# A change to a kernel

A Trainium2 kernel in raw Bass. Each change is traced through the code before it is run; then its result is given, and at the end why.

## The inputs

From the reference program:

~~~python
kernel_name = 'mk_cond_resid_d4_seqx_r8_c07b4d'
~~~

The reference program's inputs, by name, type and shape:

~~~text
x: float32 [32, 32, 256]
itok_B_1_198: int32 [32]
itok_B_0_6: int32 [32]
itok_Bx257_0_4111: int32 [32, 257]
itok_B_37_3939: int32 [32]
itok_B_0_15: int32 [32]
L0_cond_weights: float32 [200, 32, 32]
L1_cond_W: float32 [256, 256]
L1_cond_A: float32 [8, 16, 256]
L1_cond_Bm: float32 [8, 256, 16]
L1_cond_scalings: float32 [8]
L2_cond_Wq: float32 [256, 256]
L2_cond_Wk: float32 [128, 256]
L2_cond_Wv: float32 [128, 256]
L2_cond_Wo: float32 [256, 256]
L2_cond_q_norm_scale: float32 [32]
L2_cond_k_norm_scale: float32 [32]
L2_cond_k_blocks: float32 [4112, 4, 16, 32]
L2_cond_v_blocks: float32 [4112, 4, 16, 32]
L3_cond_W: float32 [16, 256, 256]
L3_cond_b: float32 [16, 256]
~~~

## The kernel

This version passes the check below. Parts that the changes do not touch are left out, as marked.

~~~python
from contextlib import ExitStack
import numpy as np
import concourse.bass as bass
from concourse import mybir
from concourse.alu_op_type import AluOpType as ALU
ACT = mybir.ActivationFunctionType
AX = mybir.AxisListType
F32 = mybir.dt.float32
BF16 = mybir.dt.bfloat16
I32 = mybir.dt.int32
P = 128
B, T, D = 32, 32, 256
KC = D // P
B4 = P // T
NT = B // B4
H, G, HD = 8, 4, 32
GS = H // G
KV = G * HD
BLOCK, WINDOW, NBLK = 16, 128, 257
SLOTS = 257
NPOOL = 16 * NBLK
SCALE = float(D) ** -0.5
EPS = 1e-6
THETA = 10000.0
ADAPTERS, RANK = 8, 16
EXPERTS = 16
WB = 11
KEYS = WB * BLOCK
KB = KEYS - P
BP, BT_ = P // BLOCK, WB - P // BLOCK
NU = 3
SEQS = (11, 11, 10)
PU = tuple(s * WB for s in SEQS)
UCOL = (0, PU[0], PU[0] + PU[1])
FLAT = B * WB
UNIT_OF = [b // SEQS[0] for b in range(B)]
NW = 3
NWI = B * NW
ROWS = NWI * BLOCK
NONE = 2000
PAIRS = B // 2
NE = 16
LAST = WINDOW + BLOCK - 2
BIG = 1e30
TWO_PI_HI = 6.28125
TWO_PI_MID = 0.0019350051879882812
TWO_PI_LO = 2 * np.pi - TWO_PI_HI - TWO_PI_MID
ROUND = 12582912.0
PI_SAFE = 3.1415925
EARLY = ("unit_seq", "unit_blk", "unit_row", "wr_seq", "wr_blk", "wr_row", "in_tile", "quad", "inv")
# ... lines 51 to 88 left out
def program(nc, x, cond, adapter_idx, table, kv_lens, expert_ids, W0, W1, A1, B1, s1, Wq, Wk, Wv, Wo, q_norm, k_norm,
# ... lines 90 to 92 left out
    def sb(name, shape, dt=F32):
        return ctx.enter_context(nc.sbuf_tensor(name, shape, dt))
    def sem(name):
        return ctx.enter_context(nc.semaphore(name))
    with ctx:
        wr_rows = nc.dram_tensor("wr_rows", [ROWS, 2 * KV], F32).ap()
        wr_blocks = wr_rows.rearrange("(p o) c -> p (o c)", o=BLOCK)
        kv_rows = nc.dram_tensor("kv_rows", [NU, P, BLOCK * 2 * KV], F32).ap()
        mask_rows = nc.dram_tensor("mask_rows", [P, KEYS + LAST], BF16).ap()
        cst = sb("cst", [P, cols.width])
        def C(name, parts=P, a=0, b=None):
            lo, hi = cols.at[name]
            return cst[0:parts, lo + a:(hi if b is None else lo + b)]
        ident = C("ident")
        ones = sb("ones", [P, P])
        eps = sb("eps", [P, 1])
        warm = sb("warm", [P, 2])
        natQ = sb("natQ", [P, 2 * 4 * D])
        nat = natQ[:, :].rearrange("p (c m d) -> p c m d", c=2, m=4)
        QT = natQ[:, :].rearrange("p (n b c) -> p n b c", n=NT, b=B4)
        natA = sb("natA", [P, D])
        natB = sb("natB", [P, KC, P])
        AT = sb("AT", [P, KC, P])
        BT = sb("BT", [P, D])
        WoT = sb("WoT", [P, GS, D])
        BKV = natA
# ... lines 119 to 134 left out
        S = kvn_m[:, 0:2 * 4 * KEYS].rearrange("p (i u j r) -> p i u j r", i=2, u=2, j=2)
# ... lines 136 to 140 left out
        PTA = x1_m[:, 0:2 * 4 * P].rearrange("p (i j u r) -> p i j u r", i=2, j=2, u=2)
        PTB = x1_m[:, 2 * 4 * P:2 * 4 * P + 2 * 2 * P].rearrange("p (i u r) -> p i u r", i=2, u=2)
# ... lines 143 to 145 left out
        be = [xaT[:, n * D:(n + 1) * D] for n in range(4)] + [natA[:, :], natB[:, :, :].rearrange("p c o -> p (c o)"),
                                                              AT[:, :, :].rearrange("p c o -> p (c o)"), BT[:, :]]
# ... lines 148 to 160 left out
        CH = BLOCK * 2 * KV
        blkp = [sb(f"blkp{u}", [P, CH]) for u in range(NU)]
        by_o = [t[:, :].rearrange("p (o k c) -> p o k c", o=BLOCK, k=2) for t in blkp]
        blkw = blkp[2]
        We = lambda b: blkp[(0, 2)[b % NE // 8]][:, (b % 8) * KC * D:(b % 8 + 1) * KC * D].rearrange("p (c o) -> p c o", c=KC)
        We4 = lambda g: blkp[(0, 2)[g % B4 // 2]][:, g % 2 * B4 * KC * D:(g % 2 + 1) * B4 * KC * D] \
            .rearrange("p (b c o) -> p b c o", b=B4, c=KC)
        kt_m = sb("kt_m", [P, B * KEYS])
        vm_m = sb("vm_m", [P, B * P])
        vt_m = sb("vt_m", [P, B * P])
        KT = kt_m[:, :].rearrange("p (b r) -> p b r", b=B)
        Vm = vm_m[:, :].rearrange("p (b c) -> p b c", b=B)
        Vt = vt_m[:, :].rearrange("p (b i c) -> p b i c", b=PAIRS, i=2)
        RAW = BLOCK * KV
        mask_m = sb("mask_m", [P, B * KEYS // 2])
        mask = mask_m[:, :].bitcast(BF16).rearrange("p (b r) -> p b r", b=B)
# ... lines 177 to 212 left out
        eid_i = sb("eid_i", [P, NT], I32)
# ... lines 214 to 220 left out
        bank = [ctx.enter_context(nc.psum_tensor(f"bank{i}", [P, 512], F32)) for i in range(8)]
# ... lines 222 to 231 left out
        s_perm = {i: sem(f"blocks_permuted{i[0]}{i[1]}") for i in raw}
# ... lines 233 to 239 left out
        s_l0, s_x1A = sem("mix_done"), sem("x1_kept")
# ... lines 241 to 244 left out
        s_an, s_ar, s_tr, s_rt = sem("angles_ready"), sem("angles_reduced"), sem("trig_ready"), sem("rotation_ready")
        s_kss, s_krt, s_qss, s_qrt, s_nstep, s_kready, s_qready = (sem(n) for n in (
            "k_sums_ready", "k_roots_ready", "q_sums_ready", "q_roots_ready", "norm_step", "k_ready", "q_ready"))
        s_span, s_spanm, s_spanw, s_shift, s_mask = (sem(n) for n in (
            "span_squared", "span_mask_ready", "span_mask_written", "shifts_ready", "masks_loaded"))
        s_vz = sem("v_tails_zeroed")
        s_vo, s_v = [sem(f"values_out{u}") for u in range(NU)], [sem(f"values_back{u}") for u in range(NU)]
        s_kt, s_ktk = sem("k_turned"), sem("k_turned_kept")
# ... lines 253 to 255 left out
        s_wo, s_x3, s_l3, s_res = sem("wo_done"), sem("x3_kept"), sem("layer3_done"), sem("result_ready")
        s_we = [sem(f"experts_loaded{i}") for i in range(NE // B4)]
        s_wx = sem("residual_added")
        s_be = [sem(f"expert_bias_loaded{i}") for i in range(2)]
        s_out = [sem(f"output_written{i}") for i in range(2)]
        turned_mix = xaT[0:T, :].rearrange("c (d n q) -> c n q d", n=NT, q=B4)
        mix_part = lambda h, q: (mix[T * q:T * q + T, 4 * h:4 * h + 4, T * q:T * q + T], turned_mix[:, 4 * h:4 * h + 4, q, :])
# ... lines 263 to 266 left out
        def permutation(i):
            u, kv = i
            n = P if u < NU else NWI
            dst = blkp[u] if u < NU else blkw
            return dst[0:n, :].rearrange("p (o k g d) -> p k g o d", o=BLOCK, k=2, g=G)[:, kv, :, :, :], \
                raw[i][0:n, :].rearrange("p (g o d) -> p g o d", g=G, o=BLOCK)
        MIX_DVE, MIX_ACT = ((0, 0), (0, 1), (0, 2), (1, 0), (1, 1)), ((0, 3), (1, 2), (1, 3))
        KT_BANK = (3, 4, 0, 7, 3, 4, 7, 0, 7, 0, 7, 7)
        KT_FREE = (0, 0, 0, 0, 1, 2, 4, 3, 7, 8, 9, 11)
        Q_BANK = (1, 2, 1, 2)
        QT_BANK = (5, 6)
        QT_STEP = {1: 4, 2: 5, 3: 6, 4: 7}
        KT_STEP = {0: (6, 7), 1: (8, 9), 2: (10,), 3: (11,)}
        L1_BANK = (5, 6)
        TURN, PV, PROJECT, LAYER3 = 1, 2, 4, 4
        ADD_X, KEEP_O, KEEP_X3, RESULT = 3, 4, 5, 6
# ... lines 283 to 288 left out
        def _(sp):
# ... lines 290 to 301 left out
            sp.dma_start(adp_i[:, :], adapter_idx.partition_broadcast(P)).then_inc(s_adp, 16)
            sp.dma_start(scal[:, :], s1.unsqueeze(1).broadcast_to([ADAPTERS, RANK])).then_inc(s_adp, 16)
            sp.dma_start(ids_i[:, :], expert_ids.partition_broadcast(P)).then_inc(s_ids, 16)
            for j, w in enumerate((q_norm, k_norm)):
                sp.dma_start(ns[:, j, 0, :], w.partition_broadcast(P)).then_inc(s_norms, 16)
            sp.dma_start(nat[:, :, 1, :], Wq.rearrange("(c p) d -> p c d", p=P)).then_inc(s_qw, 16)
            sp.dma_start(nat[:, :, 3, :], Wo.rearrange("(c p) d -> p c d", p=P)).then_inc(s_wo_l, 16)
            sp.wait_ge(s_spanm, 1)
            sp.dma_start(mask_rows, span_m[:, :]).then_inc(s_spanw, 16)
            sp.wait_ge(s_spanw, 16)
            sp.wait_ge(s_shift, 1)
            def load_mask(b):
                x = sp.value_load(shift_i[0:1, b:b + 1], min_val=0, max_val=LAST)
                sp.dma_start(mask[:, b, :], mask_rows[:, bass.ds(x, KEYS)]).then_inc(s_mask, 16)
            for b in range(8):
                load_mask(b)
            for kv in range(2):
                sp.wait_ge(s_perm[NU, kv], 1)
            sp.dma_start(wr_blocks, blkw[0:NWI, :]).then_inc(s_base, 16)
            for b in range(8, B):
                load_mask(b)
            sp.wait_ge(s_ids, 16)
            def expert(b):
                if b < NE:
                    if b % 8 == 0:
                        u = (0, 2)[b // 8]
                        sp.wait_ge(s_kt, 4 * (u + 1))
                        sp.wait_ge(s_vo[u], 16)
                else:
                    sp.wait_ge(s_l3, (b - NE) // B4 + 1)
                e = sp.value_load(ids_i[0:1, b:b + 1], min_val=0, max_val=EXPERTS - 1)
                sp.dma_start(We(b), W3[bass.ds(e, 1), :, :].rearrange("e (c p) o -> p (e c) o", p=P)) \
                    .then_inc(s_we[b % NE // B4], 16)
            def values_out(u):
                sp.wait_ge(s_patch[u], 16)
                sp.dma_start(kv_rows[u], blkp[u][:, :]).then_inc(s_vo[u], 16)
            def values_back(u):
                sp.wait_ge(s_vo[u], 16)
                if u == 0:
                    sp.wait_ge(s_vz, 2)
                    for i in ((0, 0), (0, 1)):
                        sp.wait_ge(s_perm[i], 1)
                b0, b1 = SEQS[0] * u, SEQS[0] * u + SEQS[u]
                src = kv_rows[u][0:PU[u], :].rearrange("(b j) (o k c) -> (j o) b k c", j=WB, o=BLOCK, k=2)[:, :, 1, :]
                for i in range(2):
                    b = b0 + (b0 + i) % 2
                    main, tail, lo = (KB, 0, KB) if i else (0, P, 0)
                    sp.dma_start(Vm[:, b:b1:2, :], src[main:main + P, b - b0::2, :]).then_inc(s_v[u], 16)
                    sp.dma_start(Vt[lo:lo + KB, b // 2:(b1 - 1 - i) // 2 + 1, i, :], src[tail:tail + KB, b - b0::2, :]).then_inc(s_v[u], 16)
            values_out(0)
            values_back(0)
            values_out(1)
            for b in range(4):
                expert(b)
            values_back(1)
            values_out(2)
            for b in range(4, 8):
                expert(b)
            values_back(2)
            for b in range(8, NE):
                expert(b)
            nxt = NE
# ... lines 364 to 373 left out
        def _(pool):
            ptt = pool.tensor_tensor
            steps = [0]
            def link(ins):
                steps[0] += 1
                ins.then_inc(s_ps, 1)
                pool.wait_ge(s_ps, steps[0])
# ... lines 381 to 387 left out
            def of_tokens(dst, src, add):
                link(ptt(sel8[:, :, :], src.rearrange("p (n b) -> p n b", b=B4), C("quad").unsqueeze(1).broadcast_to([P, NT, B4]), ALU.mult))
                link(ptt(sel8[:, :, 0:2], sel8[:, :, 0:2], sel8[:, :, 2:4], ALU.add))
                link(ptt(dst[:, :].unsqueeze(2), sel8[:, :, 0:1], sel8[:, :, 1:2], ALU.add))
                if add is not None:
                    link(ptt(dst[:, :], dst[:, :], add.broadcast_to([P, NT]), ALU.add))
# ... lines 394 to 396 left out
            ptt(ang[:, :, 0, :], pos[:, :].unsqueeze(2).broadcast_to([P, NT, HD // 2]),
                C("inv").unsqueeze(1).broadcast_to([P, NT, HD // 2]), ALU.mult).then_inc(s_an, 1)
            pool.wait_ge(s_tidx, 1)
            table_1 = table.rearrange("b s -> (b s)").unsqueeze(1)
            for u in (NU, 0, 1, 2):
                n = P
                pool.indirect_dma_start(out=tab_i[0:n, u:u + 1], out_offset=None, in_=table_1,
                                        in_offset=bass.IndirectOffsetOnAxis(ap=tidx_i[0:n, u:u + 1], axis=0)).then_inc(s_tab[u], 16)
            def load_blocks(i):
                u, kv = i
                n = P
                pool.wait_ge(s_tab[u], 16)
                pool.indirect_dma_start(out=raw[i][0:n, :], out_offset=None, in_=(pool_k, pool_v)[kv],
                                        in_offset=bass.IndirectOffsetOnAxis(ap=tab_i[0:n, u:u + 1], axis=0)).then_inc(s_raw[i], 16)
            pool.wait_ge(s_mixt, 1)
            for i in ((NU, 0), (NU, 1), (0, 0), (0, 1), (1, 0), (1, 1)):
                load_blocks(i)
            pool.wait_ge(s_l0, 4)
            load_blocks((2, 0))
            pool.wait_ge(s_vz, 1)
            load_blocks((2, 1))
            pool.wait_ge(s_wo_l, 16)
            for oc in range(KC):
                pool.tensor_copy(wo_s[:, oc, :].rearrange("p (s g d) -> p g s d", s=GS, g=G),
                                 nat[:, oc, 3, :].rearrange("p (g s d) -> p g s d", g=G, s=GS)).then_inc(s_wop, 1)
            pool.wait_ge(s_idf, 1)
            of_tokens(eid, idf[:, :], None)
            pool.sem_inc(s_eid, 1)
            pool.wait_ge(s_rowi, B4)
            pool.wait_ge(s_base, 16)
            for n in range(NT):
                if n % 4 == 0:
                    pool.wait_ge(s_kready, n // 4 + 1)
                    pool.wait_ge(s_vk, n // 4 + 1)
                pool.indirect_dma_start(out=wr_rows, out_offset=bass.IndirectOffsetOnAxis(ap=row_i[:, n:n + 1], axis=0),
                                        in_=kvn[:, n, :], in_offset=None, bounds_check=ROWS - 1, oob_is_err=False).then_inc(s_new, 16)
            pool.wait_ge(s_new, 16 * NT)
            pool.wait_ge(s_pidx, 1)
            for u in range(NU):
                for kv in range(2):
                    pool.wait_ge(s_perm[u, kv], 1)
                pool.indirect_dma_start(out=blkp[u][:, :], out_offset=None, in_=wr_blocks,
                                        in_offset=bass.IndirectOffsetOnAxis(ap=patch_i[:, u:u + 1], axis=0),
                                        bounds_check=NWI - 1, oob_is_err=False).then_inc(s_patch[u], 16)
            pool.wait_ge(s_eidi, 1)
            pool.wait_ge(s_l1, 4)
            for n in range(NT):
                pool.indirect_dma_start(out=be[n], out_offset=None, in_=b3,
                                        in_offset=bass.IndirectOffsetOnAxis(ap=eid_i[:, n:n + 1], axis=0)).then_inc(s_be[n // 4], 16)
            for p in range(PAIRS - 1):
                pool.wait_ge(s_ri, p + 1)
                e_ = pr[:, p % 2, :, :].rearrange("p u r -> p (u r)").rearrange("p (i r) -> p i r", i=4)
                pool.tensor_tensor(e_, e_, ri[:, p % 2, :].unsqueeze(2).broadcast_to([P, 4, KEYS]),
                                   ALU.mult).then_inc(s_pn, 1)
        @block.scalar
        def _(act):
            act.dma_start(cst[:, cols.early:], consts[:, cols.early:]).then_inc(s_cst, 16)
            act.dma_start(nat[:, :, 0, :], W1.rearrange("(c p) d -> p c d", p=P)).then_inc(s_w1, 16)
            act.wait_ge(s_set, 2)
            act.activation(warm[:, 0:1], eps[:, 0:1], ACT.Sin)
            act.wait_ge(s_cst, 16)
            act.activation(span[:, :], C("iota"), ACT.Square, bias=C("half")).then_inc(s_span, 1)
            square = lambda j: bank[j][:, :].rearrange("p (c o) -> p c o", c=2)
            act.wait_ge(s_kvT, 1)
# ... lines 461 to 463 left out
            for h, q in MIX_ACT:
                dst, src = mix_part(h, q)
                act.copy(dst, src).then_inc(s_mixA, 1)
            act.wait_ge(s_w1T, 1)
            act.copy(W1T, square(0)).then_inc(s_w1Tk, 1)
# ... lines 469 to 474 left out
            def keep_x1(h):
                for c in range(KC):
                    act.wait_ge(s_l0, 2 * h + c + 1)
                    act.copy(x1T[:, c, 512 * h:512 * h + 512], bank[(5, 6, 4, 3)[2 * h + c]][:, :]).then_inc(s_x1A, 1)
            def permute(i):
                dst, src = permutation(i)
                act.wait_ge(s_raw[i], 16)
                if i[0] == 2:
                    act.wait_ge(s_base, 16)
                act.copy(dst, src).then_inc(s_perm[i], 1)
            def keep_k(i):
                act.wait_ge(s_kp, i + 1)
                b_ = bank[1 + i][:, :].rearrange("p (t c) -> p t c", t=4)
                if i == 0:
                    act.wait_ge(s_perm[NU, 0], 1)
                act.activation(ksq[:, 4 * i:4 * i + 4, :], b_, ACT.Square).then_inc(s_kk, 1)
                act.copy(kvn[:, 4 * i:4 * i + 4, 0:KV], b_).then_inc(s_kk, 1)
            def keep_v(i):
                act.wait_ge(s_vp, i + 1)
                act.copy(kvn[:, 4 * i:4 * i + 4, KV:2 * KV], bank[3 + i][:, :].rearrange("p (t c) -> p t c", t=4)).then_inc(s_vk, 1)
            def root_k(h):
                act.wait_ge(s_kss, h + 1)
                act.activation(rstdk[:, 4 * h:4 * h + 4, :], ssk[:, 4 * h:4 * h + 4, :], ACT.Sqrt,
                               bias=eps[:, 0:1], scale=1.0 / HD).then_inc(s_krt, 1)
            def keep_qn(t):
                act.wait_ge(s_qp, t + 1)
                if t == 0:
                    act.wait_ge(s_woT, 1)
                b_ = bank[Q_BANK[t]][:, :].rearrange("p (j c) -> p j c", j=2)
                act.copy(qn[:, 2 * t:2 * t + 2, :], b_).then_inc(s_qk, 1)
                if t >= 2:
                    act.wait_ge(s_qss, t - 1)
                else:
                    act.wait_ge(s_kss, 2)
                    act.wait_ge(s_kready, 2)
                act.activation(q_sq(t).rearrange("p n h e -> p n (h e)"), b_, ACT.Square).then_inc(s_qk, 1)
            def root_q(h):
                act.wait_ge(s_qss, h + 1)
                act.activation(rstd[:, 2 * h:2 * h + 2, :], ssq[:, 2 * h:2 * h + 2, :], ACT.Sqrt,
                               bias=eps[:, 0:1], scale=1.0 / HD).then_inc(s_qrt, 1)
            def keep_qt(t, b_):
                act.wait_ge(s_qtr, t + 1 if t >= B4 else t // 2 * 2 + 2)
                act.copy(QT[:, t, :, :].rearrange("p b (s t) -> p s b t", s=GS),
                         b_.rearrange("p (s b t) -> p s b t", s=GS, b=B4)).then_inc(s_qt, 1)
            def keep_x2(k):
                act.wait_ge(s_l1, k + 1)
                act.copy(x2T[:, k % 2, 512 * (k // 2):512 * (k // 2) + 512], bank[L1_BANK[k % 2]][:, :]).then_inc(s_x2, 1)
            def keep_kt(c):
                u = c // 4
                act.wait_ge(s_kt, c + 1)
                dst = kt_m[:, SEQS[0] * u * KEYS:SEQS[0] * u * KEYS + PU[u] * BLOCK].rearrange("p (j o) -> p j o", o=BLOCK)
                act.copy(dst[:, :, 4 * (c % 4):4 * (c % 4) + 4],
                         bank[KT_BANK[c]][:, :].rearrange("p (o j) -> p j o", o=4)[:, 0:PU[u], :]).then_inc(s_ktk, 1)
            keep_x1(0)
            keep_x1(1)
# ... lines 530 to 543 left out
            permute((0, 1))
            keep_k(1)
            root_k(1)
            permute((1, 0))
            keep_v(1)
            act.wait_ge(s_woT, 1)
            act.copy(WoT[:, :, :], square(0)).then_inc(s_woTk, 1)
            permute((1, 1))
            keep_x2(0)
            keep_x2(1)
            keep_qn(0)
            root_q(0)
            keep_qn(1)
            root_q(1)
            permute((2, 1))
            keep_x2(2)
            keep_x2(3)
            keep_qn(2)
            act.wait_ge(s_perm[2, 1], 1)
            act.activation(vt_m[:, 0:RAW], ones[:, 0:1].broadcast_to([P, RAW]), ACT.Copy, scale=0.0).then_inc(s_vz, 1)
            root_q(2)
            keep_qn(3)
            root_q(3)
            act.activation(warm[:, 1:2], eps[:, 0:1], ACT.Exp)
            for c in range(6):
                if c == 0:
                    act.wait_ge(s_perm[1, 0], 1)
                    act.wait_ge(s_perm[1, 1], 1)
                keep_kt(c)
                if c == 3:
                    for t in range(2):
                        keep_qt(t, bank[QT_BANK[0]][:, t * D:t * D + D])
            for t in range(2):
                keep_qt(2 + t, bank[QT_BANK[1]][:, t * D:t * D + D])
            for n in range(PAIRS + TURN):
                if n < PAIRS:
                    for u in range(2):
# ... lines 581 to 585 left out
                            act.activation(pr_seq(n % 2, u, j), S[:, n % 2, u, j, :], ACT.Exp,
                                           bias=nb[:, n % 2, 2 * u + j:2 * u + j + 1], scale=-1.0,
                                           accum_out=rs[:, n % 2, 2 * u + j:2 * u + j + 1]).then_inc(s_exp, 1)
                for c in KT_STEP.get(n, ()):
                    keep_kt(c)
                p = n - TURN
                if 0 <= p < PAIRS:
                    act.wait_ge(s_pt, 2 * p + 1)
# ... lines 594 to 597 left out
                    act.copy(PTB[:, p % 2, :, :], bank[1][:, 0:2 * P].rearrange("p (u r) -> p u r", u=2)).then_inc(s_ptb, 1)
                    if n in QT_STEP:
                        keep_qt(QT_STEP[n], bank[1][:, D:2 * D])
        @block.vector
        def _(dve):
            ix = [0]
            def step(ins):
                ix[0] += 1
                ins.then_inc(s_ix, 1)
                dve.wait_ge(s_ix, ix[0])
            def side(ins):
                ix[0] += 1
                ins.then_inc(s_ix, 1)
            def settle():
                dve.wait_ge(s_ix, ix[0])
# ... lines 613 to 674 left out
            def scale_down(h):
                dve.wait_ge(s_xa, h + 1)
                if h == 0:
                    dve.wait_ge(s_am, 1)
                    dve.wait_ge(s_mix, 5)
                    dve.wait_ge(s_mixA, 3)
                tt(xaT[:, 512 * h:512 * h + 512].rearrange("p (b t) -> p b t", t=T),
                   bank[5 + h][:, :].rearrange("p (b t) -> p b t", t=T),
                   amask[:, 16 * h:16 * h + 16].unsqueeze(2).broadcast_to([P, 16, T]), ALU.mult).then_inc(s_xas, 1)
            def permute(i):
                dst, src = permutation(i)
                dve.wait_ge(s_raw[i], 16)
                if i[0] == 2:
                    dve.wait_ge(s_base, 16)
                cp(dst, src).then_inc(s_perm[i], 1)
            def rotations(j):
                for k in range(2):
                    for hf in range(2):
                        e = slice(HD // 2 * hf, HD // 2 * hf + HD // 2)
                        tt(rot[:, j, k, :, e], trig[:, :, 1 - k, :],
                           ns[:, j, k, e].unsqueeze(1).broadcast_to([P, NT, HD // 2]), ALU.mult).then_inc(s_rt, 1)
# ... lines 696 to 701 left out
            CNT = FLAT + NWI
# ... lines 703 to 724 left out
            def nlink(ins):
                nstep[0] += 1
                ins.then_inc(s_nstep, 1)
                dve.wait_ge(s_nstep, nstep[0])
# ... lines 729 to 733 left out
                def sums():
                    dve.wait_ge(kept, 2 * i + 2)
                    red(ss[:, tiles, :], sq, AX.X, ALU.add).then_inc(ready, 1)
                def scale():
                    dve.wait_ge(rooted, i + 1)
                    nlink(dve.reciprocal(rr[:, tiles, :], rr[:, tiles, :]))
                    nlink(tt(heads, heads, rr[:, tiles, :].unsqueeze(3).broadcast_to(whole), ALU.mult))
                def turn():
                    nstep[0] += 1
                    tt(cosp, heads, table_of(0), ALU.mult).then_inc(s_nstep, 1)
                    nlink(tt(sinp, heads, table_of(1), ALU.mult))
                def add():
                    nstep[0] += 2
                    tt(heads[:, :, :, e0], cosp[:, :, :, e0], sinp[:, :, :, e1], ALU.add).then_inc(s_nstep, 1)
                    tt(heads[:, :, :, e1], cosp[:, :, :, e1], sinp[:, :, :, e0], ALU.add).then_inc(s_nstep, 1)
                    dve.wait_ge(s_nstep, nstep[0])
                    dve.sem_inc(done, 1)
# ... lines 751 to 766 left out
            dve.wait_ge(s_eid, 1)
            cp(eid_i[:, :], eid[:, :]).then_inc(s_eidi, 1)
            rotations(0)
            permute((2, 0))
            dve.wait_ge(s_rt, 8)
            for i in range(4):
                for piece in q_part[i]:
                    piece()
            for n in range(PAIRS + RESULT):
                if n < PAIRS:
                    if n == 0:
                        dve.wait_ge(s_mask, 16 * B)
                        dve.wait_ge(s_new, 16 * NT)
                    if n >= 2:
                        dve.wait_ge(s_exp, 4 * (n - 1))
                    dve.wait_ge(s_sc, n + 1)
                    for u in range(2):
# ... lines 784 to 794 left out
                if 1 <= n <= PAIRS:
# ... lines 796 to 798 left out
                    if p == PAIRS - 1:
                        dve.wait_ge(s_ri, PAIRS)
                        dve.wait_ge(s_pn, PAIRS - 1)
                        e_ = pr[:, p % 2, :, :].rearrange("p u r -> p (u r)").rearrange("p (i r) -> p i r", i=4)
                        tt(e_, e_, ri[:, p % 2, :].unsqueeze(2).broadcast_to([P, 4, KEYS]), ALU.mult).then_inc(s_pn, 1)
                g = group_at(n, RESULT)
                if g is not None:
                    dve.wait_ge(s_l3, g + 1)
                    dve.wait_ge(s_be[g // 4], 64)
                    if g >= 2:
                        dve.wait_ge(s_out[g % 2], 16 * (g // 2))
                    tt(res[:, g % 2, :], bank[7][:, D:2 * D], be[g], ALU.add).then_inc(s_res, 1)
                g = group_at(n, KEEP_O)
                if g is not None:
                    dve.wait_ge(s_pv, 2 * g + 2)
                    if g >= 2:
                        dve.wait_ge(s_wo, g - 1)
                    cp(oT[:, g % 2, :, :, :].rearrange("p b s t -> p b (s t)"),
                       bank[0][:, 0:D].rearrange("p (b c) -> p b c", b=B4)).then_inc(s_ot, 1)
                g = group_at(n, ADD_X)
                if g is not None:
                    dve.wait_ge(s_we[g % B4], 16 * B4 * (g // B4 + 1))
                    for kc in range(KC):
                        w_ = We4(g)[:, :, kc, kc * P:(kc + 1) * P]
                        tt(w_, w_, ident.unsqueeze(1).broadcast_to([P, B4, P]), ALU.add).then_inc(s_wx, 1)
        @block.tensor
        def _(pe):
            mm, tr = pe.matmul, pe.transpose
            def turn_square(j, src, m):
                for kc in range(KC):
                    for oc in range(KC):
                        c0 = kc * D + oc * P
                        i_ = tr(bank[j][:, c0:c0 + P], src[:, oc, m, kc * P:(kc + 1) * P], ident)
                return i_
            def mix_down(h):
                pe.wait_ge(s_mix, (3, 5)[h])
                pe.wait_ge(s_mixA, (1, 3)[h])
                pe.wait_ge(s_x, 32)
                if h == 1:
                    pe.wait_ge(s_aTk, 2)
                for c in range(KC):
                    for t in range(4):
                        i_ = mm(bank[(5, 6, 4, 3)[2 * h + c]][:, t * P:(t + 1) * P], xin[:, 4 * h + t, c * P:(c + 1) * P],
                                mix[:, 4 * h + t, :], start=True, stop=True)
                    i_.then_inc(s_l0, 1)
            def down(h):
                pe.wait_ge(s_x1A, 2 * (h + 1))
                for kc in range(KC):
                    i_ = mm(bank[5 + h][:, :], AT[:, kc, :], x1T[:, kc, 512 * h:512 * h + 512], start=(kc == 0), stop=(kc == KC - 1))
                i_.then_inc(s_xa, 1)
# ... lines 849 to 862 left out
            def layer1(k):
                oc, h = k % 2, k // 2
                if k == 0:
                    pe.wait_ge(s_w1Tk, 1)
                    pe.wait_ge(s_aTk, 2)
                if k >= 2:
                    pe.wait_ge(s_x2, k - 1)
                o = bank[L1_BANK[k % 2]]
                for kc in range(KC):
                    mm(o[:, :], W1T[:, kc, oc * P:(oc + 1) * P], x1T[:, kc, 512 * h:512 * h + 512], start=(kc == 0), stop=False)
                mm(o[:, :], BT[:, oc * P:(oc + 1) * P], xaT[:, 512 * h:512 * h + 512], start=False, stop=True).then_inc(s_l1, 1)
# ... lines 874 to 887 left out
            def turn_q(t, b_):
                pe.wait_ge(s_qready, t // 2 + 1)
                for c in range(GS):
                    i_ = tr(b_[:, c * P:c * P + P], qn[:, t, c * KV:(c + 1) * KV], ident)
                i_.then_inc(s_qtr, 1)
            def turn_k(c):
                u = c // 4
                if c % 4 == 0:
                    pe.wait_ge(s_patch[u], 16)
                if c < 2:
                    pe.wait_ge(s_vk, c + 1)
                elif c == 2:
                    pe.wait_ge(s_woTk, 1)
                elif c == 3:
                    pe.wait_ge(s_qTk, 2)
                else:
                    pe.wait_ge(s_ktk, KT_FREE[c])
                for o in range(4):
                    i_ = tr(bank[KT_BANK[c]][:, o * P:o * P + PU[u]], by_o[u][0:PU[u], 4 * (c % 4) + o, 0, :], ident[0:PU[u], 0:PU[u]])
                i_.then_inc(s_kt, 1)
            def scores(p):
                if p == 0:
                    pe.wait_ge(s_qk, 8)
                    pe.wait_ge(s_ktk, 5)
                if p == 1:
                    pe.wait_ge(s_ktk, 6)
                for j in range(2):
                    pe.wait_ge(s_ktk, 4 * (UNIT_OF[2 * p + j] + 1))
                if p % 4 == 0:
                    pe.wait_ge(s_qt, p // 2 + 4 if p // 4 < 1 else 2 * (p // 4 + 1))
                if p:
                    pe.wait_ge(s_mx, 4 * p - 2)
                for j in range(2):
                    b = 2 * p + j
                    for u in range(2):
                        for k in range(2):
                            h = slice(HD * (2 * u + k), HD * (2 * u + k) + HD)
                            i_ = mm(bank[2 + (2 * p + u) % 3][GS * T * k:GS * T * k + GS * T, j * KEYS:(j + 1) * KEYS],
                                    QT[h, b // B4, b % B4, :], KT[h, b, :], start=True, stop=True)
                i_.then_inc(s_sc, 1)
            def turn_probs(p):
                pe.wait_ge(s_pn, p + 1)
                if p >= 2:
                    pe.wait_ge(s_pta, p - 1)
                else:
                    pe.wait_ge(s_qt, 4)
                for j in range(2):
                    for u in range(2):
                        i_ = tr(bank[5 + p % 2][:, (2 * j + u) * P:(2 * j + u + 1) * P], pr_main(p % 2, u, j), ident)
                i_.then_inc(s_pt, 1)
                if p >= 1:
                    pe.wait_ge(s_ptb, p)
                    if p + TURN - 1 in QT_STEP:
                        pe.wait_ge(s_qt, QT_STEP[p + TURN - 1] + 1)
                if p + TURN in QT_STEP:
                    turn_q(QT_STEP[p + TURN], bank[1][:, D:2 * D])
                for u in range(2):
                    i_ = tr(bank[1][:, u * P:(u + 1) * P], pr_tails(p % 2, u), ident)
                i_.then_inc(s_pt, 1)
            def pv(p):
                pe.wait_ge(s_pta, p + 1)
                pe.wait_ge(s_ptb, p + 1)
                if p == 0:
                    pe.wait_ge(s_ktk, 10)
                if p % 2 == 0 and p:
                    pe.wait_ge(s_ot, p // 2)
                pe.wait_ge(s_v[UNIT_OF[2 * p]], 64)
                pe.wait_ge(s_v[UNIT_OF[2 * p + 1]], 64)
                for j in range(2):
                    b = 2 * p + j
                    for tail in range(2):
                        for k in range(G):
                            o = bank[0][HD * k:HD * k + HD, (b % B4) * GS * T:(b % B4 + 1) * GS * T]
                            c = slice(GS * T * (k % 2), GS * T * (k % 2) + GS * T)
                            v = slice(HD * k, HD * k + HD)
                            if not tail:
                                mm(o, Vm[:, b, v], PTA[:, p % 2, j, k // 2, c], start=True, stop=False)
                            else:
                                i_ = mm(o, Vt[:, p, j, v], PTB[:, p % 2, k // 2, c], start=False, stop=True)
                i_.then_inc(s_pv, 1)
            def project(g):
                pe.wait_ge(s_ot, g + 1)
                if g:
                    pe.wait_ge(s_res, g)
                else:
                    pe.wait_ge(s_ktk, 12)
                for oc in range(KC):
                    for s in range(GS):
                        i_ = mm(bank[7][:, oc * P:(oc + 1) * P], WoT[:, s, oc * P:(oc + 1) * P], oT[:, g % 2, :, s, :],
                                start=(s == 0), stop=(s == GS - 1))
                i_.then_inc(s_wo, 1)
            def layer3(g):
                pe.wait_ge(s_x3, g + 1)
                pe.wait_ge(s_wx, KC * (g + 1))
                o = bank[7][:, D:2 * D]
                for j in range(B4):
                    b = B4 * g + j
                    for kc in range(KC):
                        i_ = mm(o[T * j:T * j + T, :], x3T[:, g % 2, kc, T * j:T * j + T], We(b)[:, kc, :],
                                start=(kc == 0), stop=(kc == KC - 1))
                i_.then_inc(s_l3, 1)
# ... lines 989 to 1022 left out
            CNT = FLAT + NWI
# ... lines 1024 to 1040 left out
            pe.wait_ge(s_wop, KC)
            pe.wait_ge(s_rowi, B4)
            for s in range(GS):
                for oc in range(KC):
# ... lines 1045 to 1055 left out
            for c in range(4):
                turn_k(c)
            pe.wait_ge(s_x2, 4)
            for t in range(2):
                turn_q(t, bank[QT_BANK[0]][:, t * D:t * D + D])
            for c in range(4, 6):
                turn_k(c)
            for t in range(2):
                turn_q(2 + t, bank[QT_BANK[1]][:, t * D:t * D + D])
            scores(0)
            for n in range(PAIRS):
                if n + 1 < PAIRS:
                    scores(n + 1)
                for c in KT_STEP.get(n, ()):
                    turn_k(c)
                g = group_at(n, PROJECT)
                if g is not None:
                    project(g)
# ... lines 1074 to 1076 left out
                    pv(n - PV)
                if g is not None:
                    layer3(g)
            pv(PAIRS - 2)
            turn_probs(PAIRS - 1)
            project(NT - 2)
            pv(PAIRS - 1)
# ... lines 1084 to 1086 left out
_INS = ["x", "itok_B_1_198", "itok_B_0_6", "itok_Bx257_0_4111", "itok_B_37_3939", "itok_B_0_15", "L0_cond_weights",
# ... lines 1088 to 1090 left out
def kernel(**inputs):
# ... lines 1092 to 1095 left out
    for name in _INS:
        a = np.ascontiguousarray(inputs[name])
        arrays[f"in_{name}"] = a
        args.append(nc.dram_tensor(f"in_{name}", a.shape, mybir.dt.from_np(a.dtype), kind="ExternalInput").ap())
    c = Columns().data
    arrays["in_consts"] = c
    args.append(nc.dram_tensor("in_consts", c.shape, F32, kind="ExternalInput").ap())
    args.append(nc.dram_tensor("out", (B, T, D), F32, kind="ExternalOutput").ap())
# ... lines 1104 to 1107 left out
~~~

## The check

Each version is built for the chip and then run in the instruction-level simulator with its race detector on. The run must end, and the outputs must be finite and agree with the reference within bounds. A version can fail by a data race, a semaphore race, a deadlock, NaN or inf, wrong values, a read of memory that it has not written, or a refusal by the build. The simulator fills memory that was never written with NaN and refuses most reads of bytes that still belong to an earlier tile.

## Change 1, to the kernel above

~~~diff
--- before.py
+++ after.py
@@ -40,6 +40,7 @@
 NONE = 2000
 PAIRS = B // 2
 NE = 16
+MB = 8
 LAST = WINDOW + BLOCK - 2
 BIG = 1e30
 TWO_PI_HI = 6.28125
@@ -97,7 +98,7 @@
     with ctx:
         wr_rows = nc.dram_tensor("wr_rows", [ROWS, 2 * KV], F32).ap()
         wr_blocks = wr_rows.rearrange("(p o) c -> p (o c)", o=BLOCK)
-        kv_rows = nc.dram_tensor("kv_rows", [NU, P, BLOCK * 2 * KV], F32).ap()
+        v_rows = nc.dram_tensor("v_rows", [NU, P, BLOCK, KV], F32).ap()
         mask_rows = nc.dram_tensor("mask_rows", [P, KEYS + LAST], BF16).ap()
         cst = sb("cst", [P, cols.width])
         def C(name, parts=P, a=0, b=None):
@@ -162,8 +163,8 @@
         blkp = [sb(f"blkp{u}", [P, CH]) for u in range(NU)]
         by_o = [t[:, :].rearrange("p (o k c) -> p o k c", o=BLOCK, k=2) for t in blkp]
         blkw = blkp[2]
-        We = lambda b: blkp[(0, 2)[b % NE // 8]][:, (b % 8) * KC * D:(b % 8 + 1) * KC * D].rearrange("p (c o) -> p c o", c=KC)
-        We4 = lambda g: blkp[(0, 2)[g % B4 // 2]][:, g % 2 * B4 * KC * D:(g % 2 + 1) * B4 * KC * D] \
+        We = lambda b: blkp[b % NE // 8][:, (b % 8) * KC * D:(b % 8 + 1) * KC * D].rearrange("p (c o) -> p c o", c=KC)
+        We4 = lambda g: blkp[g % B4 // 2][:, g % 2 * B4 * KC * D:(g % 2 + 1) * B4 * KC * D] \
             .rearrange("p (b c o) -> p b c o", b=B4, c=KC)
         kt_m = sb("kt_m", [P, B * KEYS])
         vm_m = sb("vm_m", [P, B * P])
@@ -245,8 +246,9 @@
         s_an, s_ar, s_tr, s_rt = sem("angles_ready"), sem("angles_reduced"), sem("trig_ready"), sem("rotation_ready")
         s_kss, s_krt, s_qss, s_qrt, s_nstep, s_kready, s_qready = (sem(n) for n in (
             "k_sums_ready", "k_roots_ready", "q_sums_ready", "q_roots_ready", "norm_step", "k_ready", "q_ready"))
-        s_span, s_spanm, s_spanw, s_shift, s_mask = (sem(n) for n in (
-            "span_squared", "span_mask_ready", "span_mask_written", "shifts_ready", "masks_loaded"))
+        s_span, s_spanm, s_spanw, s_shift = (sem(n) for n in (
+            "span_squared", "span_mask_ready", "span_mask_written", "shifts_ready"))
+        s_mask = [sem(f"masks_loaded{i}") for i in range(B // MB)]
         s_vz = sem("v_tails_zeroed")
         s_vo, s_v = [sem(f"values_out{u}") for u in range(NU)], [sem(f"values_back{u}") for u in range(NU)]
         s_kt, s_ktk = sem("k_turned"), sem("k_turned_kept")
@@ -256,7 +258,7 @@
         s_wo, s_x3, s_l3, s_res = sem("wo_done"), sem("x3_kept"), sem("layer3_done"), sem("result_ready")
         s_we = [sem(f"experts_loaded{i}") for i in range(NE // B4)]
         s_wx = sem("residual_added")
-        s_be = [sem(f"expert_bias_loaded{i}") for i in range(2)]
+        s_be = [sem(f"expert_bias_loaded{i}") for i in range(NT)]
         s_out = [sem(f"output_written{i}") for i in range(2)]
         turned_mix = xaT[0:T, :].rearrange("c (d n q) -> c n q d", n=NT, q=B4)
         mix_part = lambda h, q: (mix[T * q:T * q + T, 4 * h:4 * h + 4, T * q:T * q + T], turned_mix[:, 4 * h:4 * h + 4, q, :])
@@ -271,12 +273,14 @@
             return dst[0:n, :].rearrange("p (o k g d) -> p k g o d", o=BLOCK, k=2, g=G)[:, kv, :, :, :], \
                 raw[i][0:n, :].rearrange("p (g o d) -> p g o d", g=G, o=BLOCK)
         MIX_DVE, MIX_ACT = ((0, 0), (0, 1), (0, 2), (1, 0), (1, 1)), ((0, 3), (1, 2), (1, 3))
-        KT_BANK = (3, 4, 0, 7, 3, 4, 7, 0, 7, 0, 7, 7)
-        KT_FREE = (0, 0, 0, 0, 1, 2, 4, 3, 7, 8, 9, 11)
+        KT_BANK = (3, 4, 0, 7, 0, 7, 0, 7, 7, 7, 7, 7)
+        KT_FREE = (0, 0, 0, 0, 3, 4, 5, 6, 8, 9, 10, 11)
         Q_BANK = (1, 2, 1, 2)
         QT_BANK = (5, 6)
-        QT_STEP = {1: 4, 2: 5, 3: 6, 4: 7}
-        KT_STEP = {0: (6, 7), 1: (8, 9), 2: (10,), 3: (11,)}
+        QT_STEP = {3: 4, 4: 5, 6: 6, 7: 7}
+        KT_STEP = {0: (4, 5), 1: (6, 7), 2: (8, 9), 3: (10, 11)}
+        Q_STEP = {0: (2, 1), 1: (2, 2), 2: (2, 3), 3: (3, 1), 4: (3, 2), 5: (3, 3)}
+        BIAS_STEP = 2
         L1_BANK = (5, 6)
         TURN, PV, PROJECT, LAYER3 = 1, 2, 4, 4
         ADD_X, KEEP_O, KEEP_X3, RESULT = 3, 4, 5, 6
@@ -312,19 +316,17 @@
             sp.wait_ge(s_shift, 1)
             def load_mask(b):
                 x = sp.value_load(shift_i[0:1, b:b + 1], min_val=0, max_val=LAST)
-                sp.dma_start(mask[:, b, :], mask_rows[:, bass.ds(x, KEYS)]).then_inc(s_mask, 16)
-            for b in range(8):
-                load_mask(b)
+                sp.dma_start(mask[:, b, :], mask_rows[:, bass.ds(x, KEYS)]).then_inc(s_mask[b // MB], 16)
             for kv in range(2):
                 sp.wait_ge(s_perm[NU, kv], 1)
             sp.dma_start(wr_blocks, blkw[0:NWI, :]).then_inc(s_base, 16)
-            for b in range(8, B):
+            for b in range(2 * MB):
                 load_mask(b)
             sp.wait_ge(s_ids, 16)
             def expert(b):
                 if b < NE:
                     if b % 8 == 0:
-                        u = (0, 2)[b // 8]
+                        u = b // 8
                         sp.wait_ge(s_kt, 4 * (u + 1))
                         sp.wait_ge(s_vo[u], 16)
                 else:
@@ -334,7 +336,7 @@
                     .then_inc(s_we[b % NE // B4], 16)
             def values_out(u):
                 sp.wait_ge(s_patch[u], 16)
-                sp.dma_start(kv_rows[u], blkp[u][:, :]).then_inc(s_vo[u], 16)
+                sp.dma_start(v_rows[u, 0:PU[u]], by_o[u][0:PU[u], :, 1, :]).then_inc(s_vo[u], 16)
             def values_back(u):
                 sp.wait_ge(s_vo[u], 16)
                 if u == 0:
@@ -342,21 +344,27 @@
                     for i in ((0, 0), (0, 1)):
                         sp.wait_ge(s_perm[i], 1)
                 b0, b1 = SEQS[0] * u, SEQS[0] * u + SEQS[u]
-                src = kv_rows[u][0:PU[u], :].rearrange("(b j) (o k c) -> (j o) b k c", j=WB, o=BLOCK, k=2)[:, :, 1, :]
+                src = v_rows[u, 0:PU[u]].rearrange("(b j) o c -> (j o) b c", j=WB)
                 for i in range(2):
                     b = b0 + (b0 + i) % 2
                     main, tail, lo = (KB, 0, KB) if i else (0, P, 0)
                     sp.dma_start(Vm[:, b:b1:2, :], src[main:main + P, b - b0::2, :]).then_inc(s_v[u], 16)
                     sp.dma_start(Vt[lo:lo + KB, b // 2:(b1 - 1 - i) // 2 + 1, i, :], src[tail:tail + KB, b - b0::2, :]).then_inc(s_v[u], 16)
             values_out(0)
+            for b in range(2 * MB, 2 * MB + 4):
+                load_mask(b)
             values_back(0)
-            values_out(1)
             for b in range(4):
                 expert(b)
+            values_out(1)
+            for b in range(2 * MB + 4, 3 * MB):
+                load_mask(b)
             values_back(1)
-            values_out(2)
             for b in range(4, 8):
                 expert(b)
+            values_out(2)
+            for b in range(3 * MB, B):
+                load_mask(b)
             values_back(2)
             for b in range(8, NE):
                 expert(b)
@@ -409,12 +417,8 @@
                 pool.indirect_dma_start(out=raw[i][0:n, :], out_offset=None, in_=(pool_k, pool_v)[kv],
                                         in_offset=bass.IndirectOffsetOnAxis(ap=tab_i[0:n, u:u + 1], axis=0)).then_inc(s_raw[i], 16)
             pool.wait_ge(s_mixt, 1)
-            for i in ((NU, 0), (NU, 1), (0, 0), (0, 1), (1, 0), (1, 1)):
+            for i in ((NU, 0), (NU, 1), (0, 0), (0, 1)):
                 load_blocks(i)
-            pool.wait_ge(s_l0, 4)
-            load_blocks((2, 0))
-            pool.wait_ge(s_vz, 1)
-            load_blocks((2, 1))
             pool.wait_ge(s_wo_l, 16)
             for oc in range(KC):
                 pool.tensor_copy(wo_s[:, oc, :].rearrange("p (s g d) -> p g s d", s=GS, g=G),
@@ -422,6 +426,14 @@
             pool.wait_ge(s_idf, 1)
             of_tokens(eid, idf[:, :], None)
             pool.sem_inc(s_eid, 1)
+            for kv in range(2):
+                pool.wait_ge(s_perm[NU, kv], 1)
+            load_blocks((1, 0))
+            load_blocks((1, 1))
+            pool.wait_ge(s_l0, 4)
+            load_blocks((2, 0))
+            pool.wait_ge(s_vz, 1)
+            load_blocks((2, 1))
             pool.wait_ge(s_rowi, B4)
             pool.wait_ge(s_base, 16)
             for n in range(NT):
@@ -432,22 +444,27 @@
                                         in_=kvn[:, n, :], in_offset=None, bounds_check=ROWS - 1, oob_is_err=False).then_inc(s_new, 16)
             pool.wait_ge(s_new, 16 * NT)
             pool.wait_ge(s_pidx, 1)
-            for u in range(NU):
+            def patch(u):
                 for kv in range(2):
                     pool.wait_ge(s_perm[u, kv], 1)
                 pool.indirect_dma_start(out=blkp[u][:, :], out_offset=None, in_=wr_blocks,
                                         in_offset=bass.IndirectOffsetOnAxis(ap=patch_i[:, u:u + 1], axis=0),
                                         bounds_check=NWI - 1, oob_is_err=False).then_inc(s_patch[u], 16)
+            patch(0)
+            patch(1)
+            pool.wait_ge(s_vo[0], 16)
+            patch(2)
             pool.wait_ge(s_eidi, 1)
             pool.wait_ge(s_l1, 4)
-            for n in range(NT):
-                pool.indirect_dma_start(out=be[n], out_offset=None, in_=b3,
-                                        in_offset=bass.IndirectOffsetOnAxis(ap=eid_i[:, n:n + 1], axis=0)).then_inc(s_be[n // 4], 16)
             for p in range(PAIRS - 1):
                 pool.wait_ge(s_ri, p + 1)
                 e_ = pr[:, p % 2, :, :].rearrange("p u r -> p (u r)").rearrange("p (i r) -> p i r", i=4)
                 pool.tensor_tensor(e_, e_, ri[:, p % 2, :].unsqueeze(2).broadcast_to([P, 4, KEYS]),
                                    ALU.mult).then_inc(s_pn, 1)
+                n = p - BIAS_STEP
+                if 0 <= n < NT:
+                    pool.indirect_dma_start(out=be[n], out_offset=None, in_=b3,
+                                            in_offset=bass.IndirectOffsetOnAxis(ap=eid_i[:, n:n + 1], axis=0)).then_inc(s_be[n], 16)
         @block.scalar
         def _(act):
             act.dma_start(cst[:, cols.early:], consts[:, cols.early:]).then_inc(s_cst, 16)
@@ -544,37 +561,31 @@
             permute((0, 1))
             keep_k(1)
             root_k(1)
-            permute((1, 0))
             keep_v(1)
             act.wait_ge(s_woT, 1)
             act.copy(WoT[:, :, :], square(0)).then_inc(s_woTk, 1)
-            permute((1, 1))
             keep_x2(0)
             keep_x2(1)
             keep_qn(0)
             root_q(0)
             keep_qn(1)
             root_q(1)
-            permute((2, 1))
+            act.wait_ge(s_perm[2, 1], 1)
+            act.activation(vt_m[:, 0:RAW], ones[:, 0:1].broadcast_to([P, RAW]), ACT.Copy, scale=0.0).then_inc(s_vz, 1)
             keep_x2(2)
             keep_x2(3)
             keep_qn(2)
-            act.wait_ge(s_perm[2, 1], 1)
-            act.activation(vt_m[:, 0:RAW], ones[:, 0:1].broadcast_to([P, RAW]), ACT.Copy, scale=0.0).then_inc(s_vz, 1)
-            root_q(2)
             keep_qn(3)
-            root_q(3)
-            act.activation(warm[:, 1:2], eps[:, 0:1], ACT.Exp)
-            for c in range(6):
+            for c in range(4):
                 if c == 0:
                     act.wait_ge(s_perm[1, 0], 1)
                     act.wait_ge(s_perm[1, 1], 1)
                 keep_kt(c)
-                if c == 3:
-                    for t in range(2):
-                        keep_qt(t, bank[QT_BANK[0]][:, t * D:t * D + D])
-            for t in range(2):
-                keep_qt(2 + t, bank[QT_BANK[1]][:, t * D:t * D + D])
+            for t in range(4):
+                keep_qt(t, bank[QT_BANK[t // 2]][:, t % 2 * D:t % 2 * D + D])
+            root_q(2)
+            root_q(3)
+            act.activation(warm[:, 1:2], eps[:, 0:1], ACT.Exp)
             for n in range(PAIRS + TURN):
                 if n < PAIRS:
                     for u in range(2):
@@ -586,8 +597,8 @@
                             act.activation(pr_seq(n % 2, u, j), S[:, n % 2, u, j, :], ACT.Exp,
                                            bias=nb[:, n % 2, 2 * u + j:2 * u + j + 1], scale=-1.0,
                                            accum_out=rs[:, n % 2, 2 * u + j:2 * u + j + 1]).then_inc(s_exp, 1)
-                for c in KT_STEP.get(n, ()):
-                    keep_kt(c)
+                if n in KT_STEP:
+                    keep_kt(KT_STEP[n][0])
                 p = n - TURN
                 if 0 <= p < PAIRS:
                     act.wait_ge(s_pt, 2 * p + 1)
@@ -598,6 +609,8 @@
                     act.copy(PTB[:, p % 2, :, :], bank[1][:, 0:2 * P].rearrange("p (u r) -> p u r", u=2)).then_inc(s_ptb, 1)
                     if n in QT_STEP:
                         keep_qt(QT_STEP[n], bank[1][:, D:2 * D])
+                if n in KT_STEP:
+                    keep_kt(KT_STEP[n][1])
         @block.vector
         def _(dve):
             ix = [0]
@@ -767,16 +780,20 @@
             dve.wait_ge(s_eid, 1)
             cp(eid_i[:, :], eid[:, :]).then_inc(s_eidi, 1)
             rotations(0)
-            permute((2, 0))
+            for i in ((1, 0), (1, 1), (2, 0), (2, 1)):
+                permute(i)
             dve.wait_ge(s_rt, 8)
-            for i in range(4):
+            for i in range(2):
                 for piece in q_part[i]:
                     piece()
+            for i in range(2, 4):
+                q_part[i][0]()
             for n in range(PAIRS + RESULT):
                 if n < PAIRS:
                     if n == 0:
-                        dve.wait_ge(s_mask, 16 * B)
                         dve.wait_ge(s_new, 16 * NT)
+                    if n % (MB // 2) == 0:
+                        dve.wait_ge(s_mask[2 * n // MB], 16 * MB)
                     if n >= 2:
                         dve.wait_ge(s_exp, 4 * (n - 1))
                     dve.wait_ge(s_sc, n + 1)
@@ -804,7 +821,7 @@
                 g = group_at(n, RESULT)
                 if g is not None:
                     dve.wait_ge(s_l3, g + 1)
-                    dve.wait_ge(s_be[g // 4], 64)
+                    dve.wait_ge(s_be[g], 16)
                     if g >= 2:
                         dve.wait_ge(s_out[g % 2], 16 * (g // 2))
                     tt(res[:, g % 2, :], bank[7][:, D:2 * D], be[g], ALU.add).then_inc(s_res, 1)
@@ -815,6 +832,9 @@
                         dve.wait_ge(s_wo, g - 1)
                     cp(oT[:, g % 2, :, :, :].rearrange("p b s t -> p b (s t)"),
                        bank[0][:, 0:D].rearrange("p (b c) -> p b c", b=B4)).then_inc(s_ot, 1)
+                if n in Q_STEP:
+                    i, piece = Q_STEP[n]
+                    q_part[i][piece]()
                 g = group_at(n, ADD_X)
                 if g is not None:
                     dve.wait_ge(s_we[g % B4], 16 * B4 * (g // B4 + 1))
@@ -908,11 +928,7 @@
             def scores(p):
                 if p == 0:
                     pe.wait_ge(s_qk, 8)
-                    pe.wait_ge(s_ktk, 5)
-                if p == 1:
-                    pe.wait_ge(s_ktk, 6)
-                for j in range(2):
-                    pe.wait_ge(s_ktk, 4 * (UNIT_OF[2 * p + j] + 1))
+                pe.wait_ge(s_ktk, 4 * (UNIT_OF[2 * p + 1] + 1))
                 if p % 4 == 0:
                     pe.wait_ge(s_qt, p // 2 + 4 if p // 4 < 1 else 2 * (p // 4 + 1))
                 if p:
@@ -948,7 +964,7 @@
                 pe.wait_ge(s_pta, p + 1)
                 pe.wait_ge(s_ptb, p + 1)
                 if p == 0:
-                    pe.wait_ge(s_ktk, 10)
+                    pe.wait_ge(s_ktk, 7)
                 if p % 2 == 0 and p:
                     pe.wait_ge(s_ot, p // 2)
                 pe.wait_ge(s_v[UNIT_OF[2 * p]], 64)
@@ -1056,18 +1072,14 @@
             for c in range(4):
                 turn_k(c)
             pe.wait_ge(s_x2, 4)
-            for t in range(2):
-                turn_q(t, bank[QT_BANK[0]][:, t * D:t * D + D])
-            for c in range(4, 6):
-                turn_k(c)
-            for t in range(2):
-                turn_q(2 + t, bank[QT_BANK[1]][:, t * D:t * D + D])
+            for t in range(4):
+                turn_q(t, bank[QT_BANK[t // 2]][:, t % 2 * D:t % 2 * D + D])
             scores(0)
             for n in range(PAIRS):
                 if n + 1 < PAIRS:
                     scores(n + 1)
-                for c in KT_STEP.get(n, ()):
-                    turn_k(c)
+                if n in KT_STEP:
+                    turn_k(KT_STEP[n][0])
                 g = group_at(n, PROJECT)
                 if g is not None:
                     project(g)
@@ -1077,6 +1089,8 @@
                     pv(n - PV)
                 if g is not None:
                     layer3(g)
+                if n in KT_STEP:
+                    turn_k(KT_STEP[n][1])
             pv(PAIRS - 2)
             turn_probs(PAIRS - 1)
             project(NT - 2)
~~~

### Trace

1. The hunks, in order.
- `MB = 8` is new. `kv_rows` becomes `v_rows` [3,128,16,128].
- `We`/`We4` use blkp[0] and blkp[1] instead of blkp[0] and blkp[2].
- `s_mask` becomes four semaphores and `s_be` eight.
- `KT_BANK`, `KT_FREE`, `QT_STEP` and `KT_STEP` change. `Q_STEP` and `BIAS_STEP` are new.
- SP: masks 0..15 load after the `wr_blocks` store, the rest between the value moves. `values_out` moves V only, and expert waits use u = b // 8.
- Pool: blocks (1,*) and (2,*) load later, `patch(2)` waits on `s_vo[0]`, and bias gathers move into the pair loop.
- ACT: three permutes are removed, the `vt_m` zeroing is earlier, `root_q(2)`/`root_q(3)` are later, and only `keep_kt` 0..3 precede the loop.
- DVE: it takes permutes (1,0), (1,1), (2,0), (2,1). The scale, turn and add of q parts 2 and 3 enter the pair loop.
- PE: `turn_k` 4..11 run in the loop, and the waits in `scores` and `pv` change.

2. Is the V copy well shaped? PU = 121, 121, 110. The source `by_o[u][0:PU[u], :, 1, :]` is [PU,16,128] and the target `v_rows[u, 0:PU[u]]` is the same. In "(b j) o c -> (j o) b c", j steps 2048 and o steps 128, so (j o) merges to step 128, count 176. Main and tail slices lie within 176. `values_back` waits on `s_vo[u]` 16, so written rows cover every read. The SBUF side takes its partition from dim 0 alone, as the Trainium skill requires. There are at most 121*16 = 1936 short runs on this side, far below the descriptor limit.

3. Can an expert load overwrite live block data? b = 0 waits `s_kt` 4 and `s_vo[0]`; b = 8 waits `s_kt` 8 and `s_vo[1]`. `turn_k` 0..3 read blkp[0] and 4..7 read blkp[1], and PE increments `s_kt` in order 0..11. `values_out(u)` is complete by its semaphore. blkp[2] receives no expert. Experts 16 and up wait on `s_l3`, by group. Both buffers are free at the load. Whether an omitted line puts another view on blkp[1] cannot be seen.

4. Masks. `s_mask[b // MB]` receives 8*16 = 128, and DVE waits 128 at n = 0, 4, 8, 12 with index 0, 1, 2, 3, where pair n uses batches 2n and 2n+1. Each wait is for the full total, so the warning about two in-flight DMAs sharing a semaphore does not bite. Masks 0..7 were already written with no wait on any raw block; 8..15 still follow `s_perm[NU]`. Could SP be stuck before masks 16..31? `expert(0)` needs `s_kt` 4, which PE reaches before its loop; `values_out(1)` needs patch(1) and `values_out(2)` needs patch(2), which needs only `s_vo[0]` and permutes. None needs a later mask.

5. Do the delayed block loads form a cycle? DVE stands at permute (1,0) until Pool loads it. Pool needs `s_wo_l`, `s_idf`, its own `s_eid` steps, then `s_perm[NU,*]`. (2,0) needs `s_l0` 4 and (2,1) needs `s_vz` 1. ACT's printed `s_vz` increment waits for `s_perm[2,1]`, so the first must be another, in omitted lines; it had to exist before ACT's permute (2,1) formerly too. It cannot be told from the print whether it precedes DVE's new permutes; printed DVE code after them has no such increment. ACT's `root_q(0)` waits for `s_qss` 1, which follows the permutes, and none of the permutes waits on ACT work after that point. Permutes (2,*) wait `s_base`, from SP, which depends on `s_perm[NU,*]`. No cycle appears.

6. Moving permutes off ACT loses ACT program order. Which later writers touch raw areas? `keep_kt(0)` waits `s_perm[1,0]` and `s_perm[1,1]`. The zeroing of `vt_m[:, 0:RAW]` waits `s_perm[2,1]`. `values_back(0)` waits `s_perm` of (0,0) and (0,1) plus `s_vz` 2. PE reads blkp[u] only after `s_patch[u]`, and `patch(u)` waits both permutes. These explicit waits, not engine order, order these accesses.

7. Q pieces. Before the loop DVE runs all of parts 0 and 1, then sums 2 and 3, waiting `s_qk` 6 and 8. ACT runs `keep_qn(2)` and `keep_qn(3)`, whose `s_qss` waits are 1 and 2. Then `keep_qt` 0..3 need `s_qready` 2, from parts 0 and 1. `root_q(2)` then waits `s_qss` 3, already coming. In the loop part 2 runs at n = 0, 1, 2 and part 3 at 3, 4, 5. `turn_q(4)` sits in `turn_probs(2)` and needs `s_qready` 3, given at DVE n = 2; `turn_q(6)` sits in `turn_probs(5)` and needs 4, given at n = 5. `scores(8)` needs `s_qt` 6, and tiles 4, 5 are turned with p = 2, 3; `scores(12)` needs 8, with p = 5, 6. Each next `turn_probs` waits `s_qt` through `QT_STEP[p+TURN-1] + 1`: p = 3 waits 5, p = 4 waits 6, p = 6 waits 7, p = 7 waits 8. The half bank is evacuated each time.

8. Where do `cosp`, `sinp` and `rot` live? `norm_rotate` is left out. They are now used beside the first Exp writes. They cannot share the two `q_sq` areas or live K/V, since the earlier overlaps already excluded those; an overlap with `pr` is neither shown nor excluded.

9. K banks. c = 4 in bank 0 needs c = 2 kept, `KT_FREE` 3; c = 5 in bank 7 needs 4; c = 6 needs 5; c = 7 needs 6; c = 8..11 in bank 7 need 8, 9, 10, 11. All match. `pv(0)` writes bank 0 after `s_ktk` 7, the last bank 0 use being c = 6. `project(0)` waits 12. Score banks 2, 3, 4 follow `s_ktk` 4, covering c = 0, 1, with `s_qk` 8 covering Q banks.

10. Loop order by hand.
- n = 0: PE runs scores(1), `turn_k(4)`, `turn_k(5)`; ACT runs exps(0), keeps 4 and 5.
- n = 1: `turn_k(6)` needs `s_ktk` 5, `turn_probs(0)`, then `turn_k(7)` needs 6. ACT keeps 6, copies the probabilities, keeps 7.
- n = 2: `turn_k(8)` needs 8, which ACT gives at the end of its n = 1; `turn_k(9)` needs 9, given before ACT's probability copies.
- n = 3: `turn_k(10)` needs 10, `turn_probs(2)` with `turn_q(4)`, `turn_k(11)` needs 11. ACT order is the same.

`scores(5)` needs 8 and `scores(11)` needs 12, both long met. Using only `UNIT_OF[2 * p + 1]` is enough, since it is never the smaller one.

11. Bias. `n = p - 2` issues be[0..7] at p = 2..9, inside range(15), after `s_l1` 4. DVE waits `s_be[g]` 16, one DMA each. Nine more semaphores are added; the total cannot be formed.

12. Weighing. Banks, counts and engine order all close. The riskiest new access is the expert load into blkp[1], closed by `sp.wait_ge(s_kt, 4 * (u + 1))` with `sp.wait_ge(s_vo[u], 16)`. The remaining doubt is a hidden overlap of the rotation scratch with attention buffers, which would be a race. No printed line shows one, so a pass is the forecast.

Verdict before the run: it passes the check (chance of passing: 76 in 100).

### Result

The version passed the check. It also gave the right result on a Trainium2 chip.

## Why change 1 passed

A near version failed with a semaphore race:

~~~text
SemaphoreRace: DVE (I-1839) waits for semaphore $238 expert_bias_loaded0 >= 16, which can be met by Pool (I-1111) (incremented it to 16) and also by Pool (I-1121) (incremented it to 32): on hardware the wait may pass after either.
~~~

From that version to this one:

~~~diff
--- before.py
+++ after.py
@@ -259,5 +259,5 @@
         s_we = [sem(f"experts_loaded{i}") for i in range(NE // B4)]
         s_wx = sem("residual_added")
-        s_be = [sem(f"expert_bias_loaded{i}") for i in range(2)]
+        s_be = [sem(f"expert_bias_loaded{i}") for i in range(NT)]
         s_out = [sem(f"output_written{i}") for i in range(2)]
         turned_mix = xaT[0:T, :].rearrange("c (d n q) -> c n q d", n=NT, q=B4)
@@ -465,5 +465,5 @@
                 if 0 <= n < NT:
                     pool.indirect_dma_start(out=be[n], out_offset=None, in_=b3,
-                                            in_offset=bass.IndirectOffsetOnAxis(ap=eid_i[:, n:n + 1], axis=0)).then_inc(s_be[n % 2], 16)
+                                            in_offset=bass.IndirectOffsetOnAxis(ap=eid_i[:, n:n + 1], axis=0)).then_inc(s_be[n], 16)
         @block.scalar
         def _(act):
@@ -822,5 +822,5 @@
                 if g is not None:
                     dve.wait_ge(s_l3, g + 1)
-                    dve.wait_ge(s_be[g % 2], 16 * (g // 2 + 1))
+                    dve.wait_ge(s_be[g], 16)
                     if g >= 2:
                         dve.wait_ge(s_out[g % 2], 16 * (g // 2))
~~~

The expert bias gathers are the place that could most easily have broken. Pool now issues them one per pair, with `n = p - BIAS_STEP`, so be[0] to be[7] start at p = 2 to 9, and DVE consumes them group by group. The wait must be one that only its own gather can meet. It is, through `s_be = [sem(f"expert_bias_loaded{i}") for i in range(NT)]`, the increment on `s_be[n]` and `dve.wait_ge(s_be[g], 16)`: one gather and one full count of 16 per semaphore.

The near version had two semaphores, `s_be[n % 2]`, and the wait `16 * (g // 2 + 1)`. For g = 0 that is `expert_bias_loaded0 >= 16`. Gathers 0 and 2 both increment it, and nothing makes Pool hold gather 2 until DVE has passed its wait or until gather 0 has landed. The message states this: the wait can be met by Pool (I-1111), to 16, and by Pool (I-1121), to 32. These are likely gathers 0 and 2.

The rule comes from the message and from the Trainium skill's DMA page: two in-flight DMAs sharing a semaphore can fill each other's count, so the wait may pass before the first has landed.

The kernel before the change also shared a semaphore among four gathers, but `dve.wait_ge(s_be[g // 4], 64)` waited for their full total, which protected it.

The trace in hindsight. The forecast was right. Step 11 decides it: "DVE waits `s_be[g]` 16, one DMA each". It gives the right fact but does not say what sharing would break, and step 12 ranks the expert load as riskier. Step 4 is false in "which needs only `s_vo[0]` and permutes": Pool runs in order, so patch(2) also follows `pool.wait_ge(s_new, 16 * NT)`, which is 128, `s_pidx` 1, and the `s_kready`, `s_vk` and `s_base` waits. None of these needs masks 16 to 31 in the printed lines. The nine added semaphores recompute (six for `s_be`, three for `s_mask`). Steps 5 and 8 rested on left-out lines: the first `s_vz` increment and the place of the rotation scratch. The pass settles both doubts for the simulator, and the correct chip run supports it.

To carry over. When DMAs that were awaited together by one total are awaited one by one, check that each wait's semaphore has no later DMA that may be in flight before the wait passes, unless that DMA is issued only after those the wait counts have landed.
